# A change to a kernel

A Trainium2 kernel in raw Bass for eight cores. Each change is traced through the code before it is run; then its result is given, and at the end why.

## The inputs

From the reference program:

~~~python
kernel_name = 'mk_sandwich_d1_jaxref_1024_826f98'
def setup_inputs(seed: int = 0):
    np.random.seed(seed)
    _w = jnp.asarray
    def _L0_attn_setup():
        import math
        import jax, jax.numpy as jnp
        import numpy as np
        N_HEAD = 16
        STEP_DIM = 4
        def _make_mask(T):
            m = jnp.tril(jnp.ones((T, T), dtype=jnp.float32))
            cols = jnp.arange(T)
            keep_col = cols % STEP_DIM != STEP_DIM - 1
            return m * keep_col[None, :].astype(jnp.float32)
        key = jax.random.key(seed)
        ks = jax.random.split(key, 9)
        B, T, C = (2, 2048, 1024)
        s = 1.0 / math.sqrt(C)
        return {'x': jax.random.normal(ks[0], (B, T, C), dtype=jnp.float32), 'Wq': jax.random.normal(ks[1], (C, C), dtype=jnp.float32) * s, 'bq': jnp.zeros((C,), dtype=jnp.float32), 'Wk': jax.random.normal(ks[2], (C, C), dtype=jnp.float32) * s, 'bk': jnp.zeros((C,), dtype=jnp.float32), 'Wv': jax.random.normal(ks[3], (C, C), dtype=jnp.float32) * s, 'bv': jnp.zeros((C,), dtype=jnp.float32), 'Wp': jax.random.normal(ks[4], (C, C), dtype=jnp.float32) * s, 'bp': jnp.zeros((C,), dtype=jnp.float32)}
    _L0_attn_in = _L0_attn_setup()
    def _L0_ffn_setup():
        import jax, jax.numpy as jnp
        import numpy as np
        NUM_OPS, B, T, D = (8, 8, 512, 1024)
        key = jax.random.key(seed)
        k1, k2, k3, k4 = jax.random.split(key, 4)
        x = jax.random.normal(k1, (B, T, D), dtype=jnp.float32)
        W = jax.random.normal(k2, (NUM_OPS, D, D), dtype=jnp.float32) * 0.02
        b = jnp.zeros((NUM_OPS, D), dtype=jnp.float32)
        logits = 0.001 * jax.random.normal(k3, (NUM_OPS,), dtype=jnp.float32)
        u = jax.random.uniform(k4, (NUM_OPS,), dtype=jnp.float32, minval=1e-06, maxval=1.0 - 1e-06)
        return {'x': x, 'W': W, 'b': b, 'logits': logits, 'u': u}
    _L0_ffn_in = _L0_ffn_setup()
    _d = {
        "L0_attn_x": _L0_attn_in["x"],
        "L0_attn_Wq": _L0_attn_in["Wq"],
        "L0_attn_bq": _L0_attn_in["bq"],
        "L0_attn_Wk": _L0_attn_in["Wk"],
        "L0_attn_bk": _L0_attn_in["bk"],
        "L0_attn_Wv": _L0_attn_in["Wv"],
        "L0_attn_bv": _L0_attn_in["bv"],
        "L0_attn_Wp": _L0_attn_in["Wp"],
        "L0_attn_bp": _L0_attn_in["bp"],
        "L0_ffn_W": _L0_ffn_in["W"],
        "L0_ffn_b": _L0_ffn_in["b"],
        "L0_ffn_logits": _L0_ffn_in["logits"],
        "L0_ffn_u": _L0_ffn_in["u"],
    }
    _x0 = _d["L0_attn_x"]
    _d["L0_attn_x"] = jax.random.normal(jax.random.fold_in(jax.random.key(seed), 1), (4, 4096, 1024), dtype=_x0.dtype)
    del _x0
    return _d
~~~

## The kernel

This version passes the check below. Parts that the changes do not touch are left out, as marked.

~~~python
import numpy as np
import ml_dtypes
import concourse.bass as bass
import concourse.mybir as mybir
from concourse.bass_utils import run_bass_kernel_spmd
from concourse.bass_core_rust import IndirectOffsetOnAxis
F32 = mybir.dt.float32
BF16 = mybir.dt.bfloat16
I32 = mybir.dt.int32
AF = mybir.ActivationFunctionType
ALU = mybir.AluOpType
AX = mybir.AxisListType
B, T, C, H, D = 4, 4096, 1024, 16, 64
KT = 3072
TQ = 2048
NT = 4
# ... lines 17 to 20 left out
BAND = 86
N0 = [0, 84, 170, 256, 340, 426]
DIAG = [[0], [1], [2, 5], [3, 4]]
def host_masks(r):
    m = np.zeros((128, 6, BAND), dtype=np.float32)
    for j in range(6):
        key = 128 * j + np.arange(128)
        pos = 4 * (key // 3) + key % 3
# ... lines 29 to 58 stand in the diff
    return {"K": 1.32, "Q": 1.73, "V": 1.73, "N": 0.5, "C": 0.3, "O": 1.73, "F": 1.73}[u[0]]
# ... lines 60 to 84 left out
def post_units():
    o = [pairs([("O", s, eh) for eh in range(2)]) for s in range(16)]
    f = [pairs([("F", s, eh) for eh in range(2)]) for s in range(16)]
# ... lines 88 to 95 stand in the diff
    out = []
# ... lines 97 to 105 left out
    return sum(w for _, _, w, _ in STEPS[s][1]) / 512
# ... lines 107 to 115 left out
TILES = token_tiles()
# ... lines 117 to 125 left out
def job_us(kind, key):
# ... lines 127 to 129 left out
    if kind in ("qk", "pv"):
        s = key if kind == "qk" else key[0]
        return (0.431 if kind == "pv" and key[1] == 2 else 0.2155) * step_us(s)
# ... lines 133 to 154 stand in the diff
           ("wv", 0, 0): 45.0, ("wv", 0, 1): 50.0, ("wk", 1, 0): 57.0, ("wk", 1, 1): 64.0,
# ... lines 156 to 162 stand in the diff
        jobs[kind, key] = (engine, job_us(kind, key), LANDS.get(kind, LAG.get(engine, 0.0)) if engine == "sp" else LAG.get(engine, 0.0),
                           [a for a in after if a is not None])
# ... lines 165 to 172 left out
        what, row, _, _ = TILES[i]
# ... lines 174 to 193 left out
    for kind, part in stream:
        u, c0, c1 = part
        after = []
# ... lines 197 to 222 left out
        for v in part_units(u) if c1 == slots(u) else ():
# ... lines 224 to 250 left out
            elif v[0] == "F":
                s = v[1]
                job("dve", "fadd", v[1:], ("made", v), ("final", s - 1) if s else None)
                if v[2]:
                    job("dve", "fstat", s, ("fadd", v[1:]))
                    job("pool", "froot", s, ("fstat", s))
# ... lines 257 to 266 stand in the diff
    job("pool", "biasrow", 0, ("made", ("O", 3, 1)))
    job("pool", "biasrow", 1, ("bcol", 0), ("biasrow", 0))
    job("sp", "brow", 0, ("biasrow", 1))
    for s in range(4):
# ... lines 271 to 281 stand in the diff
            *((("evict", ("K", 2 * t, e)), ("evict", ("K", 2 * t + 1, e)), ("evict", ("Q", t, e))) if opens else ()))
        job("act", "exp", s, ("qk", s), ("exp", s - 1) if s else None, ("pv", (s - 4, 1)) if s >= 4 else None,
# ... lines 284 to 290 stand in the diff
            ("ones", 0) if opens and t == 3 else None,
            *[("evict", ("V", p[0] // 3, p[0] % 3, 0)) for p in parts if k == 0])
        if which[1:]:
# ... lines 294 to 316 stand in the diff
            jobs[kind, key][3].append((kind, before))
    return jobs, lead, fills, attention
URGENT = {"ycopy": 1.7, "evict": 1.9, "exp": -1.6, "mask": 10.3, "bound": 5.0, "cmax": 2.8, "croot": 8.8,
# ... lines 320 to 328 left out
def lay_out(jobs, lead, fills, attention):
    landed = {("token", i): x for i, x in LOADED.items()}
    landed.update({("weight", w): x for w, x in WEIGHTS.items()})
    free = {e: 0.0 for e in ("pe", "dve", "act", "pool", "sp")}
    queue = {e: [] for e in free}
    open_ = {e: {} for e in free}
    left, follow = {}, {}
    streams = [list(attention), lead + [x for f in fills for x in f]]
# ... lines 337 to 343 stand in the diff
    shape = [True]
    def settle(k):
        engine, _, _, after = jobs[k]
# ... lines 347 to 353 left out
        landed[k] = x
# ... lines 355 to 358 left out
    for k, (_, _, _, after) in jobs.items():
# ... lines 360 to 363 left out
    for k in list(jobs):
        if not left[k] and k not in landed:
# ... lines 366 to 371 stand in the diff
        t = tile[at[0]]
# ... lines 373 to 376 left out
    while total > len(landed) - len(LOADED) - len(WEIGHTS):
        best = None
        for e in open_:
            if e == "pe":
# ... lines 381 to 387 stand in the diff
                continue
            for k, x in open_[e].items():
                rank = (max(x, free[e]), x - URGENT.get(k[0], 0.0), e, k)
                if best is None or rank[:2] < best[:2]:
                    best = rank
        if best is None:
            raise ValueError("nothing can go on: " + str([s[a:a + 2] for s, a in zip(streams, at)]))
# ... lines 395 to 418 stand in the diff
    sp.append((-393.5, "consts", 1))
    sp.append((-389.5, "consts", 2))
    dve.append((-400.0, "fixed", 0))
# ... lines 422 to 440 stand in the diff
    pool.append((landed["made", ("V", 7, 2, 1)] + 0.5, "bf", 0))
    sp.append((landed["made", ("V", 7, 2, 1)] + 0.5, "biases", 0))
    return [sorted(q, key=lambda item: item[0]) for q in (pe, dve, act, pool, sp)]
PE_Q, DVE_Q, ACT_Q, POOL_Q, SP_Q = make_order()
def numbers(queue, *kinds):
    out = {}
    for _, kind, key in queue:
        if kind in kinds:
            out[key] = len(out) + 1
    return out
UNITS = [u for _, kind, part in PE_Q if kind == "unit" and part[1] == 0
         for u in (part[0][1:] if part[0][0] == "P" else part[:1])]
# ... lines 453 to 462 left out
NEGC_N = numbers(DVE_Q, "negc")
BOUND_N = {}
for _, _kind, _key in DVE_Q:
# ... lines 466 to 470 left out
def build_nc():
# ... lines 472 to 483 left out
    bf_d = nc.dram_tensor("bf", [8, C], F32, kind="ExternalInput").ap()
# ... lines 485 to 491 stand in the diff
# ... lines 492 to 509 left out
    def over(name, shape, dt, home, skip=0):
        return nc.alloc_sbuf_tensor_at(name, shape, dt, offset=place[home] + skip)
    Ksb = sb("Ksb", [128, 8, 8, 384], BF16)
    Vsb = sb("Vsb", [128, 24, 1040], BF16)
    QY = sb("QY", [128, NT, 8, 512], BF16)
    wkb = sb("wkb", [128, 8, C], BF16)
    wqb = sb("wqb", [128, 8, C], BF16)
    wvb = sb("wvb", [128, 8, C], BF16)
    Pr = sb("Pr", [128, 4, 2, 512], BF16)
    fmA = sb("fmA", [128, 8, 384], BF16)
    fmB = sb("fmB", [128, 8, 384], BF16)
    yev = [sb(f"yev{i}", [65, C], F32) for i in range(2)]
    zb = sb("zb", [64, C], F32)
    bvb = sb("bvb", [128, C], F32)
    ksq = sb("ksq", [128, 2048], BF16)
    mk = sb("mk_sb", [128, 6, BAND], BF16)
# ... lines 526 to 542 left out
    negc = sb("negc", [128, 32], F32)
    zr = sb("zr", [128, 2, 8], F32)
    zi = sb("zi", [128, 2, 8], F32)
# ... lines 546 to 554 left out
    wpb = over("wpb", [128, 8, C], BF16, "wqb")
    wfb = over("wfb", [128, 8, C], BF16, "wkb")
# ... lines 557 to 560 left out
    xr = [over(f"xr{i}", [128, C], F32, "fmA", 4096 * i) for i in range(3)] + [over("xr3", [128, C], F32, "ksq")]
    ln3 = over("ln3", [128, C], BF16, "bvb")
    ln3T = [over("ln3Ta", [128, 8, 128], BF16, "bvb", 2048), ln3Tb]
    brow = over("brow", [128, 2, C], BF16, "QY")
    bsel = over("bsel", [128, 128], BF16, "QY", 4096)
# ... lines 566 to 578 stand in the diff
# ... lines 579 to 613 left out
    s_negc = sem("s_negc")
    s_qk = sem("s_qk")
    s_exp = sem("s_exp")
    s_mask = sem("s_mask")
    s_pv = sem("s_pv")
    s_pvhalf = sem("s_pvhalf")
    s_pairhalf = sem("s_pairhalf")
    s_ycopy = sem("s_ycopy")
    s_ycopyb = sem("s_ycopyb")
    s_zrow = [sem(f"s_zrow{i}") for i in range(2)]
    s_zinv = sem("s_zinv")
    s_zout = sem("s_zout")
    s_zback = sem("s_zback")
    s_ynorm = sem("s_ynorm")
    s_res = [sem(f"s_res{i}") for i in range(4)]
# ... lines 629 to 632 left out
    s_x1 = sem("s_x1")
# ... lines 634 to 636 left out
    s_ln3 = sem("s_ln3")
    s_turn = [sem(f"s_turn{i}") for i in range(2)]
# ... lines 639 to 647 left out
    s_ot = sem("s_ot")
    s_ft = sem("s_ft")
    s_tzbn = sem("s_tzbn")
    s_tzst = sem("s_tzst")
    s_tzlog = sem("s_tzlog")
# ... lines 653 to 658 left out
    s_tln = sem("s_tln")
# ... lines 660 to 662 left out
# ... lines 663 to 668 stand in the diff
            return (s_eva, EVA_N[u]) if u in EVA_N else (s_evd, EVD_N[u])
        if u[0] == "N":
            return s_norm, NORM_N[u]
        if u[0] == "C":
            return s_cmax, CMAX_N[u[1:]]
        return (s_zadd, ZADD_N[u[1:]]) if u[0] == "O" else (s_fadd, FADD_N[u[1:]])
    def fm_view(i):
        _, _, slot, col = TILES[i]
# ... lines 677 to 681 left out
    def tensor_engine():
        PE = nc.tensor
# ... lines 684 to 759 left out
        def unit(part):
# ... lines 761 to 780 left out
            else:
                _, n0, h = u
                a, b = (0, 8) if h == 2 else (4 * h, 4 * h + 4)
                PE.wait_ge(s_bnd, BOUND_N[n0, h] + (4 if h == 2 else 3))
                mm = PE.matmul(ps[:, a:b], cbf[:, 32:160], prodm[:, a:b], start=True, stop=True)
# ... lines 786 to 793 stand in the diff
            for c, n0, w, off in parts:
# ... lines 795 to 800 left out
        def qk_ready(t, e):
            for u in (("K", 2 * t), ("K", 2 * t + 1), ("Q", t)):
                for last in (e - 1, e):
                    ev_sem, ev_n = evicted((*u, last))
# ... lines 805 to 815 stand in the diff
                    PE.wait_ge(s_fixed, 4)
                if k > 0:
                    PE.wait_ge(s_ycopy, k)
                    PE.wait_ge(s_ycopyb, k)
            if masked(s):
                PE.wait_ge(s_mask, MASK_N[s])
            else:
# ... lines 823 to 830 stand in the diff
                pv_ready(s)
            for i, (c, n0, w, off) in enumerate(parts):
                stop = ends and i == len(parts) - 1
                if part == 2:
                    for hd in range(2):
# ... lines 836 to 842 stand in the diff
                    h = 2 * hp + hd
# ... lines 844 to 893 stand in the diff
        for _, kind, key in PE_Q:
# ... lines 895 to 898 left out
            elif kind == "qk":
# ... lines 900 to 907 stand in the diff
        V = nc.vector
# ... lines 909 to 987 left out
            V.tensor_scalar(out=cc[:, a:b], in0=pj[UNIT_N["C", n, which] % 2][:, a:b], scalar1=1e-12, scalar2=None,
                            op0=ALU.max).then_inc(s_cmax, 1)
# ... lines 990 to 995 left out
        def select():
# ... lines 997 to 1008 left out
            V.tensor_scalar(out=gsc[:, 18:19], in0=gsc[:, 17:18], scalar1=-1024.0, scalar2=8192.0,
                            op0=ALU.mult, op1=ALU.add).then_inc(s_sel, 1)
            V.tensor_scalar(out=gidx[:], in0=gsc[:, 17:18], scalar1=-1.0, scalar2=8.0,
                            op0=ALU.mult, op1=ALU.add).then_inc(s_sel, 1)
            V.wait_ge(s_sel, 6)
# ... lines 1014 to 1032 stand in the diff
            if u == ("O", 0, 0):
# ... lines 1034 to 1085 left out
        def final(s):
# ... lines 1087 to 1090 left out
            V.scalar_tensor_tensor(out=sml[:, s % 4, 1:2], in0=st[:, 12:13], scalar=st[:, 15:16],
                                   in1=sml[:, s % 4, 0:1], op0=ALU.mult, op1=ALU.add).then_inc(s_fin, 1)
        def finish(s):
            x = xr[s % 4]
            V.wait_ge(s_fin, 2 * s + 2)
# ... lines 1096 to 1109 stand in the diff
            V.scalar_tensor_tensor(out=x, in0=tail_ps[j], scalar=st[:, 15:16], in1=x,
                                   op0=ALU.mult, op1=ALU.add).then_inc(s_tx, 1)
            V.tensor_tensor(out=st[:, 48:49], in0=st[:, 12:13], in1=st[:, 15:16], op=ALU.mult).then_inc(s_tx, 1)
# ... lines 1113 to 1117 left out
            V.wait_ge(s_txst, 2 * j + 1)
# ... lines 1119 to 1132 stand in the diff
                V.scalar_tensor_tensor(out=half, in0=tail_ps[j][:, eh, :], scalar=tst[:, j, 47:48], in1=half,
                                       op0=ALU.mult, op1=ALU.add).then_inc(s_tfin, 1)
        for _, kind, key in DVE_Q:
# ... lines 1136 to 1195 left out
    def scalar_engine():
        A = nc.scalar
# ... lines 1198 to 1220 left out
        def croot(key):
# ... lines 1222 to 1225 left out
            A.activation(out=cc[:, a:b], in_=cc[:, a:b], func=AF.Exp, scale=0.5, bias=cst[:, 1:2]).then_inc(s_croot, 1)
# ... lines 1227 to 1253 stand in the diff
            A.wait_ge(s_txlog, j + 1)
            A.activation(out=st[:, 31:32], in_=st[:, 30:31], func=AF.Exp, scale=-0.5).then_inc(s_txroot, 1)
# ... lines 1256 to 1270 stand in the diff
            A.wait_ge(s_tflog, j + 1)
            A.activation(out=st[:, 47:48], in_=st[:, 46:47], func=AF.Exp, scale=-0.5).then_inc(s_tfroot, 1)
            A.wait_ge(s_tfroot, 3 * j + 1)
            A.activation(out=st[:, 51:52], in_=st[:, 44:45], func=AF.Identity, bias=st[:, 48:49],
                         scale=st[:, 47:48]).then_inc(s_tfroot, 1)
# ... lines 1276 to 1282 stand in the diff
                A.wait_ge(s_tfin, 2 * j + eh + 1)
                A.activation(out=half, in_=half, func=AF.Identity, bias=tst[:, j, 52:53],
                             scale=1.0).then_inc(s_tdone, 1)
        for _, kind, key in ACT_Q:
# ... lines 1287 to 1305 left out
            elif kind == "ycopyb":
                ycopyb(key)
# ... lines 1308 to 1322 stand in the diff
# ... lines 1323 to 1327 left out
    def pool_engine():
        G = nc.gpsimd
# ... lines 1330 to 1350 left out
        def x1root(s):
            G.wait_ge(s_xstat, s + 1)
            root(xst[:, s % 2, :], s_xroot)
        def froot(s):
# ... lines 1355 to 1368 stand in the diff
            G.dma_start(out=wpb[:, 4 * h:4 * h + 4, :],
# ... lines 1370 to 1385 left out
        for _, kind, key in POOL_Q:
# ... lines 1387 to 1407 left out
            elif kind == "wp":
                G.wait_ge(s_unit, UNIT_N["Q", 3, 7])
                load_rows(0)
                load_rows(1)
# ... lines 1412 to 1418 stand in the diff
            else:
                G.wait_ge(s_unit, UNIT_N["V", 7, 2, 1])
                G.indirect_dma_start(out=bfb[:], out_offset=None, in_=bf_d,
                                     in_offset=IndirectOffsetOnAxis(gidx[:, 0:1], 0)).then_inc(s_bf, 16)
    def sync_engine():
        S = nc.sync
# ... lines 1425 to 1446 left out
        for _, kind, key in SP_Q:
# ... lines 1448 to 1460 left out
# ... lines 1461 to 1476 stand in the diff
                S.wait_ge(s_bf, 16)
                S.dma_start(out=bcol[:, 1, :], in_=bfb[0:1, :]).then_inc(s_bcol, 16)
# ... lines 1479 to 1486 left out
            elif kind == "resid":
                if key == 0:
                    S.wait_ge(s_unit, UNIT_N["V", 7, 2, 1])
                if key >= 4:
# ... lines 1491 to 1516 stand in the diff
# ... lines 1517 to 1564 left out
~~~

## The check

Each version is built for the chip and then run in the instruction-level simulator with its race detector on. The run must end, and the outputs must be finite and agree with the reference within bounds. A version can fail by a data race, a semaphore race, a deadlock, NaN or inf, wrong values, a read of memory that it has not written, or a refusal by the build. The simulator fills memory that was never written with NaN and refuses most reads of bytes that still belong to an earlier tile.

## Change 1, to the kernel above

~~~diff
--- before.py
+++ after.py
@@ -29,30 +29,45 @@
         query = 2 * (N0[j] + np.arange(BAND)) + r
         m[:, j, :] = pos[:, None] <= query[None, :]
     return np.ascontiguousarray(m.reshape(128, 6 * BAND))
-def steps_of(t):
-    full = [[(c, 0, 512, 0)] for c in range(6 * t)]
-    diag = []
-    for js in DIAG:
-        off, parts = 0, []
-        for j in js:
-            parts.append((6 * t + j, N0[j], 512 - N0[j], off))
-            off += 512 - N0[j]
-        diag.append(parts)
-    return full + diag
+PASSES = [(t, hp, 0, 512) for t in range(NT) for hp in range(8)][:-1] + [
+    (3, 7, 0, 256), (3, 7, 256, 384), (3, 7, 384, 512)]
+def width(k):
+    return PASSES[k][3] - PASSES[k][2]
+def steps_of(t, q0, q1):
+    if q1 - q0 == 512:
+        blocks = [[c] for c in range(6 * t)] + [[6 * t + j for j in js] for js in DIAG]
+        first = [[(c, N0[c - 6 * t] if c >= 6 * t else 0) for c in cs] for cs in blocks]
+        blocks = [[(c, n0, 512 - n0) for c, n0 in cs] for cs in first]
+    else:
+        blocks = [[]]
+        for c in range(6 * t + 6):
+            n0 = max(q0, N0[c - 6 * t] if c >= 6 * t else 0)
+            if n0 < q1:
+                if sum(w for _, _, w in blocks[-1]) + q1 - n0 > 512:
+                    blocks.append([])
+                blocks[-1].append((c, n0, q1 - n0))
+    return [[(c, n0, w, sum(v for _, _, v in cs[:i])) for i, (c, n0, w) in enumerate(cs)] for cs in blocks]
 STEPS = []
 FIRST, LAST = [], []
-for _t in range(NT):
-    for _hp in range(8):
-        FIRST.append(len(STEPS) // 2)
-        STEPS += [(8 * _t + _hp, parts) for parts in steps_of(_t)]
-        LAST.append(len(STEPS) // 2 - 1)
-NP = len(STEPS) // 2
+for _k, (_t, _hp, _q0, _q1) in enumerate(PASSES):
+    FIRST.append(len(STEPS))
+    STEPS += [(_k, parts) for parts in steps_of(_t, _q0, _q1)]
+    LAST.append(len(STEPS) - 1)
+NS = len(STEPS)
 BASE = [FIRST[8 * t] for t in range(NT)]
-COUNT = [LAST[8 * t + 7] + 1 - FIRST[8 * t] for t in range(NT)]
-TAIL = [12, 13, 14, 15]
+TAIL = [14, 15]
+def bands(s):
+    k, parts = STEPS[s]
+    out = []
+    for c, n0, w, off in parts:
+        j = c - 6 * PASSES[k][0]
+        if j >= 0:
+            lo, hi = max(n0, N0[j]), min(n0 + w, N0[j] + BAND)
+            if lo < hi:
+                out.append((j, lo - N0[j], hi - N0[j], off + lo - n0))
+    return out
 def masked(s):
-    k, parts = STEPS[s]
-    return parts[0][0] >= 6 * (k // 8)
+    return bool(bands(s))
 def unit_us(u):
     if u[0] == "P":
         return 2 * unit_us(u[1])
@@ -88,8 +103,7 @@
     mid = o[0] + o[1]
     for s in range(2, 12):
         mid += o[s] + f[s - 2]
-    mid += f[10] + f[11]
-    return mid
+    return mid + f[10] + f[11] + o[12] + o[13] + f[12] + f[13]
 def part_units(u):
     return u[1:] if u[0] == "P" else (u,)
 def pieces(units):
@@ -133,22 +147,27 @@
     if kind == "exp":
         return 0.16 + 0.854 * step_us(key)
     if kind == "mask":
-        return 0.47 * len(STEPS[key][1])
+        return sum(0.2 + 0.0031 * (b - a) for _, a, b, _ in bands(key))
     if kind == "evict":
         return {"V": 0.61, "K": 0.5, "Q": 0.6}[key[0]]
     if kind == "square":
         return 0.88 if key[1] == "K" else 1.13
     if kind == "norm":
         return 0.48 if key[1] == "K" else 0.6
+    if kind in ("ycopy", "ycopyb", "ynorm"):
+        w = width(key[0] if kind == "ynorm" else key)
+        return {"ycopy": 0.61, "ycopyb": 0.5, "ynorm": 0.61}[kind] - 0.001 * (512 - w)
     return {"turnin": 0.45, "stats": 1.51, "apply": 0.74, "rstd": 0.92 if kind == "rstd" and key >= 10 else 0.6,
             "feature": 1.25 if kind == "feature" and key >= 10 else 0.93, "token": 0.4,
-            "bound": 0.8, "cmax": 0.16, "croot": 0.55, "negc": 0.2, "ycopy": 0.61, "ycopyb": 0.5, "zrow": 0.5, "zinv": 0.15,
-            "zout": 0.35, "zback": 0.5, "ynorm": 0.61, "zadd": 0.6, "zstat": 1.51, "zroot": 0.9, "x1": 1.27, "xstat": 1.51,
+            "bound": 0.8, "cmax": 0.16, "croot": 0.55, "negc": 0.2, "zrow": 0.5, "zinv": 0.15,
+            "zout": 0.35, "zback": 0.5, "zadd": 0.6, "zstat": 1.51, "zroot": 0.9, "x1": 1.27, "xstat": 1.51,
             "x1root": 0.9, "ln3": 0.74, "turn": 1.25, "fadd": 0.6, "fstat": 1.51, "froot": 0.9, "final": 1.34,
             "finish": 0.68, "store": 0.4, "resid": 0.4, "ones": 0.2, "load": 0.6, "wf": 1.0, "bcol": 0.9,
-            "biasrow": 2.0, "brow": 3.0}[kind]
+            "biasrow": 2.0, "brow": 3.0, "tailb": 3.5, "taile": 0.43, "tailf": 3.9, "tailz": 1.65, "tailzroot": 0.6,
+            "tailx": 3.3, "tailln": 2.3, "tailturn": 0.4, "tailfs": 1.65, "tailfroot": 1.2, "taillast": 1.55,
+            "tailout": 1.3, "tailstore": 0.6}[kind]
 LANDS = {"token": 9.0, "feature": 3.2, "zrow": 5.3, "zout": 1.5, "zback": 6.0, "turn": 2.3, "store": 2.3,
-         "resid": 6.2, "bcol": 3.0}
+         "resid": 6.2, "bcol": 3.0, "tailturn": 2.3, "tailstore": 2.3}
 LAG = {"pe": 0.37, "dve": 0.3, "act": 0.26, "pool": 0.17, "sp": 0.2}
 LOADED = {0: 7.2, 1: 8.7, 2: 12.4, 3: 15.8, 4: 18.4, 5: 20.6, 6: 28.0, 7: 31.0, 8: 34.0, 9: 37.0}
 WEIGHTS = {("wk", 0, 0): 14.0, ("wk", 0, 1): 22.0, ("wq", 0, 0): 31.0, ("wq", 0, 1): 40.0,
@@ -156,7 +175,8 @@
            ("wq", 1, 0): 69.0, ("wq", 1, 1): 74.0, ("wv", 1, 0): 79.0, ("wv", 1, 1): 84.0}
 LOADS = list(WEIGHTS)
 IN_TURN = ("token", "stats", "rstd", "apply", "feature", "ycopy", "ycopyb", "zrow", "zinv", "zout", "zback", "ynorm", "zstat",
-           "zroot", "x1", "xstat", "x1root", "ln3", "turn", "fstat", "froot", "final", "finish", "store", "resid")
+           "zroot", "x1", "xstat", "x1root", "ln3", "turn", "fstat", "froot", "final", "finish", "store", "resid", "tailz",
+           "tailzroot", "tailx", "tailln", "tailturn", "tailfs", "tailfroot", "taillast", "tailout", "tailstore")
 def jobs_of():
     jobs = {}
     def job(engine, kind, key, *after):
@@ -257,10 +277,11 @@
                     job("dve", "final", s, ("froot", s))
                     job("dve", "finish", s, ("final", s))
                     job("sp", "store", s, ("finish", s))
-                    job("sp", "resid", s + 4, ("store", s))
+                    if s < 12:
+                        job("sp", "resid", s + 4, ("store", s))
     for i in range(2, 12):
         job("pool", "load", i, ("weight", LOADS[i - 2]), ("load", i - 1) if i > 2 else None)
-    first = 2 * BASE[3]
+    first = BASE[3]
     for c in range(8):
         job("pool", "wf", c, ("made", ("K", 7, 7)), ("exp", first - 24 + 5 * c))
     job("sp", "bcol", 0, ("made", ("O", 3, 1)))
@@ -271,11 +292,11 @@
         job("sp", "resid", s, ("made", ("V", 7, 2, 1)))
     job("dve", "ones", 0, ("apply", 39))
     attention = []
-    for s in range(2 * NP):
+    for s in range(NS):
         k, parts = STEPS[s]
-        t, hp = k // 8, k % 8
-        new = s == 2 * FIRST[k]
-        opens = new and (hp == 0 or k == 4)
+        t, hp, q0, _ = PASSES[k]
+        new = s == FIRST[k]
+        opens = new and ((hp, q0) == (0, 0) or k == 4)
         half = hp // 4 if t == 0 else 2
         e = 3 if k == 0 else 7
         job("pe", "qk", s, ("exp", s - 2) if s >= 2 else None,
@@ -284,7 +305,7 @@
             ("negc", (t, half)) if opens else None)
         if masked(s):
             job("pool", "mask", s, ("exp", s), ("load", 5), ("mask", s - 1) if s and masked(s - 1) else None)
-        which = (0, 1) if s + 3 < 2 * NP else (2,)
+        which = (0, 1) if s + 3 < NS else (2,)
         job("pe", "pv", (s, which[0]), ("mask" if masked(s) else "exp", s), ("ycopy", k - 1) if new and k else None,
             ("ycopyb", k - 1) if new and k else None,
             ("evict", ("V", 2 * t + 1, 2, 1)) if opens and k else None,
@@ -294,23 +315,37 @@
             job("pe", "pv", (s, 1), ("pv", (s, 0)))
         if s < 3:
             attention.append(("qk", s))
-    for s in range(2 * NP):
-        if s + 3 < 2 * NP:
+    for s in range(NS):
+        if s + 3 < NS:
             attention += [("pv", (s, 0)), ("qk", s + 3), ("pv", (s, 1))]
         else:
             attention.append(("pv", (s, 2)))
-    for k in range(32):
-        last = 2 * LAST[k] + 1
-        summed = ("pv", (last, 1 if last + 3 < 2 * NP else 2))
+    for k in range(len(PASSES)):
+        last = LAST[k]
+        summed = ("pv", (last, 1 if last + 3 < NS else 2))
         job("dve", "ycopy", k, summed, ("ynorm", (k - 2, 1)) if k >= 2 else None)
         job("act", "ycopyb", k, summed, ("ynorm", (k - 2, 1)) if k >= 2 else None)
-        by = "sp" if k < 31 else "act"
+        by = "sp" if k < len(PASSES) - 1 else "act"
         job(by, "zrow", k, ("ycopy", k), ("ycopyb", k))
         job("dve", "zinv", k, ("zrow", k))
         job(by, "zout", k, ("zinv", k))
         job(by, "zback", k, ("zout", k), ("ynorm", (k - 1, 1)) if k else None)
         for hd in range(2):
             job("dve", "ynorm", (k, hd), ("zback", k))
+    for s in TAIL:
+        job("pe", "tailb", s, ("exp", NS - 16 + s), ("ynorm", (30, 1)), ("brow", 0))
+        job("pe", "taile", s, ("tailb", s), ("ynorm", (s + 18, 1)))
+        job("dve", "tailz", s, ("taile", s))
+        job("act", "tailzroot", s, ("tailz", s))
+        job("dve", "tailx", s, ("tailzroot", s), ("resid", s))
+        job("act", "tailln", s, ("tailx", s))
+        job("sp", "tailturn", s, ("tailln", s))
+        job("pe", "tailf", s, ("tailturn", s))
+        job("dve", "tailfs", s, ("tailf", s))
+        job("act", "tailfroot", s, ("tailfs", s))
+        job("dve", "taillast", s, ("tailfroot", s))
+        job("act", "tailout", s, ("taillast", s))
+        job("sp", "tailstore", s, ("tailout", s))
     for kind in IN_TURN:
         keys = sorted(key for name, key in jobs if name == kind)
         for before, key in zip(keys, keys[1:]):
@@ -337,7 +372,7 @@
     at = [0, 0]
     size = [len(f) for f in fills]
     gone = [len(lead) + sum(size[:t]) for t in range(5)]
-    tile = [STEPS[x[1] if x[0] == "qk" else x[1][0]][0] // 8 for x in attention]
+    tile = [PASSES[STEPS[x[1] if x[0] == "qk" else x[1][0]][0]][0] for x in attention]
     steps = [tile.count(t) for t in range(NT)]
     past = [sum(steps[:t]) for t in range(NT)]
     total = len(jobs)
@@ -366,6 +401,12 @@
             settle(k)
     def next_pe():
         heads = [streams[i][at[i]] if at[i] < len(streams[i]) else None for i in range(2)]
+        if heads[0] is None:
+            ends = [(max(x, free["pe"]), 2, k) for k, x in open_["pe"].items() if k[0][:4] == "tail"]
+            f = heads[1]
+            if f in open_["pe"]:
+                ends.append((max(open_["pe"][f], free["pe"]), 1, f))
+            return min(ends) if ends else None
         a, f = [None if h is None or h not in open_["pe"] else max(open_["pe"][h], free["pe"]) for h in heads]
         if a is None or f is None:
             return None if a is None and f is None else (f, 1) if a is None else (a, 0)
@@ -381,7 +422,7 @@
                 pick = next_pe()
                 if pick is None:
                     continue
-                rank = (pick[0], 0.0, e, streams[pick[1]][at[pick[1]]])
+                rank = (pick[0], 0.0, e, streams[pick[1]][at[pick[1]]] if pick[1] < 2 else pick[2])
                 if best is None or rank[:2] < best[:2]:
                     best = rank
                     which = pick[1]
@@ -395,24 +436,21 @@
         x, _, e, k = best
         _, us, lag, _ = jobs[k]
         if e == "pe":
-            wide = k[0] == "turnin" or k == ("pv", 2) or (k[0] == "unit" and k[1][0][0] != "P")
+            wide = (k[0] in ("turnin", "tailb", "taile", "tailf") or (k[0] == "pv" and k[1][1] == 2)
+                    or (k[0] == "unit" and k[1][0][0] != "P"))
             us += SWITCH * (wide != shape[0])
             shape[0] = wide
         del open_[e][k]
         queue[e].append((x, *k))
         free[e] = x + us
         land(k, x + us + lag)
-        if e == "pe":
+        if e == "pe" and which < 2:
             at[which] += 1
     return queue, landed
 def make_order():
     jobs, lead, fills, attention = jobs_of()
     queue, landed = lay_out(jobs, lead, fills, attention)
     pe, dve, act, pool, sp = [queue[e] for e in ("pe", "dve", "act", "pool", "sp")]
-    over = max(landed["pv", (2 * NP - 1, 2)], landed["finish", 11] - 13.0)
-    for i, s in enumerate(TAIL):
-        pe.append((over + 20.0 + 0.1 * i, "tailo", s))
-        pe.append((over + 30.0 + 0.1 * i, "tailf", s))
     sp.append((-400.0, "consts", 0))
     for i in range(10):
         sp.append((-399.0 + i, "token", i))
@@ -422,19 +460,6 @@
     act.append((-400.0, "warm", 0))
     act.append((LOADED[9] + 5.0, "gumbel", 0))
     dve.append((LOADED[9] + 14.0, "select", 0))
-    at = over + 13.5
-    z_at, x_at, f_at, last_at = [0.0, 1.4, 5.2, 9.0], [2.8, 6.6, 10.4, 12.8], [15.2, 18.6, 22.0, 26.0], [17.4, 21.0, 24.5, 28.3]
-    for j, s in enumerate(TAIL):
-        dve.append((at + z_at[j], "tailz", s))
-        act.append((at + z_at[j] + 1.4, "tailzroot", s))
-        dve.append((at + x_at[j], "tailx", s))
-        act.append((at + x_at[j] + 2.4, "tailln", s))
-        sp.append((at + x_at[j] + 4.5, "turn", s))
-        dve.append((at + f_at[j], "tailfs", s))
-        act.append((at + f_at[j] + 1.4, "tailfroot", s))
-        dve.append((at + last_at[j], "taillast", s))
-        act.append((at + last_at[j] + 0.6, "tailout", s))
-        sp.append((at + last_at[j] + 1.2, "tailstore", s))
     pool.append((-400.0, "load", 0))
     pool.append((-399.0, "load", 1))
     pool.append((landed["made", ("Q", 3, 7)] + 0.5, "wp", 0))
@@ -485,7 +510,7 @@
     lu_d = nc.dram_tensor("lu", [1, 16], F32, kind="ExternalInput").ap()
     mk_d = nc.dram_tensor("mk", [128, 6 * BAND], F32, kind="ExternalInput").ap()
     out_d = nc.dram_tensor("out", [TQ, C], F32, kind="ExternalOutput").ap()
-    zscr_d = nc.dram_tensor("zscr", [32, C], F32, kind="Internal").ap()
+    zscr_d = nc.dram_tensor("zscr", [len(PASSES), C], F32, kind="Internal").ap()
     part = np.arange(128)
     sel_c = np.zeros((128, 32), dtype=ml_dtypes.bfloat16)
     sel_c[0:64, 0:16] = 1.0
@@ -566,13 +591,14 @@
     tst = over("tst", [128, 4, 64], F32, "QY", 4608)
     bcol = over("bcol", [128, 2, 8], F32, "QY", 5632)
     bpart = over("bpart", [128, 3, 2, 8], BF16, "QY", 5696)
-    ln3t = [ln3, over("ln3t", [128, C], BF16, "wvb", 8192)]
+    ln3s = [over(f"ln3s{j}", [128, C], BF16, "QY", 8192 + 2048 * j) for j in range(2)]
+    ln3sT = [over(f"ln3sT{j}", [128, 8, 128], BF16, "QY", 12288 + 2048 * j) for j in range(2)]
     fm = [fmA, fmB, fmQ]
     sps = [nc.alloc_psum_tensor(f"sps{i}", [128, 2, 512], F32) for i in range(2)]
     yab = nc.alloc_psum_tensor("yab", [128, 1024], F32)
     pjs = nc.alloc_psum_tensor("pj", [128, 2, 512], F32)
     pj = [pjs[:, i, :] for i in range(2)]
-    tail_ps = [pjs[:], sps[0][:], sps[1][:], yab[:].rearrange("p (a f) -> p a f", a=2)]
+    tail_ps = [sps[(NS + j) % 2][:] for j in range(2)]
     def sem(name):
         return nc.alloc_semaphore(name=name)
     s_lead = [sem(f"s_lead{i}") for i in range(10)]
@@ -663,6 +689,7 @@
     s_tfroot = sem("s_tfroot")
     s_tfin = sem("s_tfin")
     s_tdone = sem("s_tdone")
+    s_tturn = [sem(f"s_tturn{j}") for j in range(2)]
     s_out = [sem(f"s_out{i}") for i in range(4)]
     def evicted(u):
         if u[0] in "KQV":
@@ -786,8 +813,8 @@
             mm.then_inc(s_unit, 1)
         def qk(s):
             k, parts = STEPS[s]
-            t, hp = k // 8, k % 8
-            if s == 2 * FIRST[k] and (hp == 0 or k == 4):
+            t, hp, _, _ = PASSES[k]
+            if s == FIRST[k] and (hp == 0 or k == 4):
                 qk_ready(t, 3 if k == 0 else 7)
             if s >= 2:
                 PE.wait_ge(s_exp, s - 1)
@@ -805,11 +832,11 @@
                     PE.wait_ge(ev_sem, ev_n)
         def pv_ready(s):
             k, parts = STEPS[s]
-            t, hp = k // 8, k % 8
+            t, hp, _, _ = PASSES[k]
             if k == 0:
                 for c, _, _, _ in parts:
                     PE.wait_ge(s_evd, EVD_N["V", c // 3, c % 3, 0])
-            if s == 2 * FIRST[k]:
+            if s == FIRST[k]:
                 if k == 4 or (k and hp == 0):
                     PE.wait_ge(s_evd, EVD_N["V", 2 * t + 1, 2, 1])
                 if t == 3 and hp == 0:
@@ -823,8 +850,8 @@
                 PE.wait_ge(s_exp, s + 1)
         def pv(s, part):
             k, parts = STEPS[s]
-            hp = k % 8
-            begins, ends = s == 2 * FIRST[k], s == 2 * LAST[k] + 1
+            hp = PASSES[k][1]
+            begins, ends = s == FIRST[k], s == LAST[k]
             if part == 1:
                 PE.wait_ge(s_pvhalf, s + 1)
             else:
@@ -836,7 +863,7 @@
                         h = 2 * hp + hd
                         mm = PE.matmul(yab[0:65, 512 * hd + n0:512 * hd + n0 + w],
                                        Vsb[:, c, 65 * h:65 * h + 65], Pr[:, s % 4, hd, off:off + w],
-                                       start=begins, stop=stop)
+                                       start=(begins and i == 0), stop=stop)
                     continue
                 for row in range(2):
                     hd = row ^ part ^ (s % 2)
@@ -844,50 +871,34 @@
                     mm = PE.matmul(yab[0:65, 512 * hd + n0:512 * hd + n0 + w],
                                    Vsb[64 * row:64 * row + 64, c, 65 * h:65 * h + 65],
                                    Pr[64 * row:64 * row + 64, s % 4, hd, off:off + w],
-                                   start=(begins and part == 0), stop=(stop and part == 1),
+                                   start=(begins and part == 0 and i == 0), stop=(stop and part == 1),
                                    tile_position=(64 * row, 0))
             mm.then_inc(s_pv if part > 0 else s_pvhalf, 1)
-        def tail_begin(s, eh):
-            bank = tail_ps[s - 12][:, eh, :]
-            PE.matmul(bank, bsel[:], brow[:, 0, 512 * eh:512 * eh + 512], start=True, stop=False)
-            for c in range(7):
-                PE.matmul(bank, QY[:, 3, c, 128 * (s - 12):128 * (s - 11)],
-                          wpb[:, c, 512 * eh:512 * eh + 512], start=False, stop=False)
-        def tail_end(s, eh):
-            PE.matmul(tail_ps[s - 12][:, eh, :], QY[:, 3, 7, 128 * (s - 12):128 * (s - 11)],
-                      wpb[:, 7, 512 * eh:512 * eh + 512], start=False, stop=True).then_inc(s_ot, 1)
-        def tail_o(s):
-            if s == 12:
+        def tail_begin(s):
+            j = s - 14
+            if s == 14:
                 PE.wait_ge(s_brow, 96)
                 PE.wait_ge(s_ynorm, 62)
-                for u in UNITS[-2:]:
-                    ev_sem, ev_n = evicted(u)
-                    PE.wait_ge(ev_sem, ev_n)
-            if s == 13:
-                PE.wait_ge(s_exp, 2 * NP - 1)
-            if s == 14:
-                PE.wait_ge(s_exp, 2 * NP)
-            if s == 15:
-                PE.wait_ge(s_ycopy, 32)
-                PE.wait_ge(s_ycopyb, 32)
-            tail_begin(s, 0)
-            if s < 15:
-                tail_begin(s, 1)
-            else:
-                PE.wait_ge(s_ynorm, 64)
-                for r in (12, 13, 14):
-                    tail_end(r, 0)
-                    tail_end(r, 1)
-                tail_end(15, 0)
-                tail_begin(15, 1)
-                tail_end(15, 1)
+            PE.wait_ge(s_exp, NS - 1 + j)
+            for eh in range(2):
+                bank = tail_ps[j][:, eh, :]
+                PE.matmul(bank, bsel[:], brow[:, 0, 512 * eh:512 * eh + 512], start=True, stop=False)
+                for c in range(7):
+                    PE.matmul(bank, QY[:, 3, c, 128 * (s - 12):128 * (s - 11)],
+                              wpb[:, c, 512 * eh:512 * eh + 512], start=False, stop=False)
+        def tail_end(s):
+            PE.wait_ge(s_ynorm, 2 * (s + 19))
+            for eh in range(2):
+                PE.matmul(tail_ps[s - 14][:, eh, :], QY[:, 3, 7, 128 * (s - 12):128 * (s - 11)],
+                          wpb[:, 7, 512 * eh:512 * eh + 512], start=False, stop=True).then_inc(s_ot, 1)
         def tail_f(s):
-            PE.wait_ge(s_turn[s % 2], 16 * (s // 2 + 1))
+            j = s - 14
+            PE.wait_ge(s_tturn[j], 16)
             for eh in range(2):
-                bank = tail_ps[s - 12][:, eh, :]
+                bank = tail_ps[j][:, eh, :]
                 PE.matmul(bank, bsel[:], brow[:, 1, 512 * eh:512 * eh + 512], start=True, stop=False)
                 for c in range(8):
-                    mm = PE.matmul(bank, ln3T[s % 2][:, c, :], wfb[:, c, 512 * eh:512 * eh + 512],
+                    mm = PE.matmul(bank, ln3sT[j][:, c, :], wfb[:, c, 512 * eh:512 * eh + 512],
                                    start=False, stop=(c == 7))
                 mm.then_inc(s_ft, 1)
         PE.wait_ge(s_cbf, 16)
@@ -900,8 +911,10 @@
                 qk(key)
             elif kind == "pv":
                 pv(*key)
-            elif kind == "tailo":
-                tail_o(key)
+            elif kind == "tailb":
+                tail_begin(key)
+            elif kind == "taile":
+                tail_end(key)
             else:
                 tail_f(key)
     def vector_engine():
@@ -1014,19 +1027,22 @@
             V.tensor_scalar(out=gcol[:], in0=cfs[:, 8:16], scalar1=gsc[:, 18:19], scalar2=None,
                             op0=ALU.add).then_inc(s_sel, 1)
         def ycopy(k):
-            V.wait_ge(s_pv, 2 * LAST[k] + 2)
+            _, _, q0, q1 = PASSES[k]
+            V.wait_ge(s_pv, LAST[k] + 1)
             if k >= 2:
                 V.wait_ge(s_ynorm, 2 * k - 2)
-            V.tensor_copy(out=yev[k % 2][:, 0:512], in_=yab[0:65, 0:512]).then_inc(s_ycopy, 1)
+            V.tensor_copy(out=yev[k % 2][:, 0:q1 - q0], in_=yab[0:65, q0:q1]).then_inc(s_ycopy, 1)
         def zinv(k):
             V.wait_ge(s_zrow[k % 2], 16 * (k // 2 + 1))
-            V.reciprocal(out=zi[:, k % 2, :], in_=zr[:, k % 2, :]).then_inc(s_zinv, 1)
+            n = width(k) // 64
+            V.reciprocal(out=zi[:, k % 2, 0:n], in_=zr[:, k % 2, 0:n]).then_inc(s_zinv, 1)
         def ynorm(key):
             k, hd = key
-            t, hp = k // 8, k % 8
+            t, hp, q0, q1 = PASSES[k]
+            a, b = (q1 - q0) * hd, (q1 - q0) * (hd + 1)
             V.wait_ge(s_zback, 16 * (k + 1))
-            V.tensor_tensor(out=QY[64 * hd:64 * hd + 64, t, hp, :], in0=yev[k % 2][0:64, 512 * hd:512 * hd + 512],
-                            in1=zb[:, 512 * hd:512 * hd + 512], op=ALU.mult).then_inc(s_ynorm, 1)
+            V.tensor_tensor(out=QY[64 * hd:64 * hd + 64, t, hp, q0:q1], in0=yev[k % 2][0:64, a:b],
+                            in1=zb[:, a:b], op=ALU.mult).then_inc(s_ynorm, 1)
         def zadd(key):
             s, eh = key
             u = ("O", s, eh)
@@ -1096,14 +1112,14 @@
             V.tensor_scalar(out=x[:], in0=x[:], scalar1=sml[:, s % 4, 1:2], scalar2=None,
                             op0=ALU.subtract).then_inc(s_done, 1)
         def tail_z(s):
-            j = s - 12
+            j = s - 14
             for eh in range(2):
                 V.wait_ge(s_ot, 2 * j + eh + 1)
                 V.bn_stats(out=tst[:, j, 6 * eh:6 * eh + 6], in_=tail_ps[j][:, eh, :]).then_inc(s_tzbn, 1)
             V.wait_ge(s_tzbn, 2 * j + 2)
             V.bn_aggr(out=tst[:, j, 12:14], in_=tst[:, j, 0:12]).then_inc(s_tzst, 1)
         def tail_x(s):
-            j = s - 12
+            j = s - 14
             x, st = xr[s % 4][:].rearrange("p (a f) -> p a f", a=2), tst[:, j, :]
             V.wait_ge(s_tzroot, j + 1)
             V.wait_ge(s_res[s % 4], 16 * (s // 4 + 1))
@@ -1119,14 +1135,14 @@
             V.tensor_scalar(out=st[:, 49:50], in0=st[:, 28:29], scalar1=-1.0, scalar2=None,
                             op0=ALU.mult).then_inc(s_txst, 1)
         def tail_fs(s):
-            j = s - 12
+            j = s - 14
             for eh in range(2):
                 V.wait_ge(s_ft, 2 * j + eh + 1)
                 V.bn_stats(out=tst[:, j, 32 + 6 * eh:38 + 6 * eh], in_=tail_ps[j][:, eh, :]).then_inc(s_tfbn, 1)
             V.wait_ge(s_tfbn, 2 * j + 2)
             V.bn_aggr(out=tst[:, j, 44:46], in_=tst[:, j, 32:44]).then_inc(s_tfst, 1)
         def tail_last(s):
-            j, x = s - 12, xr[s % 4]
+            j, x = s - 14, xr[s % 4]
             V.wait_ge(s_tfroot, 3 * j + 1)
             for eh in range(2):
                 half = x[:, 512 * eh:512 * eh + 512]
@@ -1227,27 +1243,30 @@
         def exp(s):
             k, parts = STEPS[s]
             wide = sum(w for _, _, w, _ in parts)
-            if s == 2 * FIRST[k] and (k % 8 == 0 or k == 4):
-                A.wait_ge(s_negc, NEGC_N[k // 8, k // 4 if k < 8 else 2])
+            t, hp, _, _ = PASSES[k]
+            if s == FIRST[k] and (hp == 0 or k == 4):
+                A.wait_ge(s_negc, NEGC_N[t, hp // 4 if t == 0 else 2])
             A.wait_ge(s_qk, s + 1)
             if s >= 4:
                 A.wait_ge(s_pv, s - 3)
             A.activation(out=Pr[:, s % 4, :, 0:wide], in_=sps[s % 2][:, :, 0:wide], func=AF.Exp,
-                         bias=negc[:, k:k + 1], scale=0.125).then_inc(s_exp, 1)
+                         bias=negc[:, 8 * t + hp:8 * t + hp + 1], scale=0.125).then_inc(s_exp, 1)
         def ycopyb(k):
-            A.wait_ge(s_pv, 2 * LAST[k] + 2)
+            _, _, q0, q1 = PASSES[k]
+            A.wait_ge(s_pv, LAST[k] + 1)
             if k >= 2:
                 A.wait_ge(s_ynorm, 2 * k - 2)
-            A.activation(out=yev[k % 2][:, 512:1024], in_=yab[0:65, 512:1024], func=AF.Copy).then_inc(s_ycopyb, 1)
+            A.activation(out=yev[k % 2][:, q1 - q0:2 * (q1 - q0)], in_=yab[0:65, 512 + q0:512 + q1],
+                         func=AF.Copy).then_inc(s_ycopyb, 1)
         def tail_zroot(s):
-            st = tst[:, s - 12, :]
-            A.wait_ge(s_tzst, s - 11)
+            st = tst[:, s - 14, :]
+            A.wait_ge(s_tzst, s - 13)
             A.activation(out=st[:, 14:15], in_=st[:, 13:14], func=AF.Ln, bias=cst[:, 0:1],
                          scale=1.0).then_inc(s_tzlog, 1)
-            A.wait_ge(s_tzlog, s - 11)
+            A.wait_ge(s_tzlog, s - 13)
             A.activation(out=st[:, 15:16], in_=st[:, 14:15], func=AF.Exp, scale=-0.5).then_inc(s_tzroot, 1)
         def tail_ln(s):
-            j, st = s - 12, tst[:, s - 12, :]
+            j, st = s - 14, tst[:, s - 14, :]
             A.wait_ge(s_txst, 2 * j + 2)
             A.activation(out=st[:, 30:31], in_=st[:, 29:30], func=AF.Ln, bias=cst[:, 0:1],
                          scale=1.0).then_inc(s_txlog, 1)
@@ -1256,15 +1275,11 @@
             A.wait_ge(s_txroot, 2 * j + 1)
             A.activation(out=st[:, 50:51], in_=st[:, 49:50], func=AF.Identity,
                          scale=st[:, 31:32]).then_inc(s_txroot, 1)
-            if s == 13:
-                A.wait_ge(s_x1, 23)
-            else:
-                A.wait_ge(s_turn[(s - 2) % 2 if s > 12 else 1], 16 * (6 if s == 12 else (s - 2) // 2 + 1))
             A.wait_ge(s_txroot, 2 * j + 2)
-            A.activation(out=ln3t[s % 2][:], in_=xr[s % 4][:], func=AF.Identity, bias=st[:, 50:51],
+            A.activation(out=ln3s[j][:], in_=xr[s % 4][:], func=AF.Identity, bias=st[:, 50:51],
                          scale=st[:, 31:32]).then_inc(s_tln, 1)
         def tail_froot(s):
-            j, st = s - 12, tst[:, s - 12, :]
+            j, st = s - 14, tst[:, s - 14, :]
             A.wait_ge(s_tfst, j + 1)
             A.activation(out=st[:, 46:47], in_=st[:, 45:46], func=AF.Ln, bias=cst[:, 0:1],
                          scale=1.0).then_inc(s_tflog, 1)
@@ -1276,7 +1291,7 @@
             A.wait_ge(s_tfroot, 3 * j + 2)
             A.activation(out=st[:, 52:53], in_=st[:, 51:52], func=AF.Identity, scale=-1.0).then_inc(s_tfroot, 1)
         def tail_out(s):
-            j, x = s - 12, xr[s % 4]
+            j, x = s - 14, xr[s % 4]
             A.wait_ge(s_tfroot, 3 * j + 3)
             for eh in range(2):
                 half = x[:, 512 * eh:512 * eh + 512]
@@ -1308,15 +1323,17 @@
             elif kind == "zrow":
                 A.wait_ge(s_ycopy, key + 1)
                 A.wait_ge(s_ycopyb, key + 1)
-                A.dma_start(out=zr[:, key % 2, :], in_=yev[key % 2][64:65, :]).then_inc(s_zrow[key % 2], 16)
+                A.dma_start(out=zr[:, key % 2, 0:width(key) // 64], in_=yev[key % 2][64:65, 0:2 * width(key)]
+                            ).then_inc(s_zrow[key % 2], 16)
             elif kind == "zout":
                 A.wait_ge(s_zinv, key + 1)
-                A.dma_start(out=zscr_d[key].rearrange("(p f) -> p f", p=128),
-                            in_=zi[:, key % 2, :]).then_inc(s_zout, 16)
+                A.dma_start(out=zscr_d[key, 0:2 * width(key)].rearrange("(p f) -> p f", p=128),
+                            in_=zi[:, key % 2, 0:width(key) // 64]).then_inc(s_zout, 16)
             elif kind == "zback":
                 A.wait_ge(s_zout, 16 * (key + 1))
                 A.wait_ge(s_ynorm, 2 * key)
-                A.dma_start(out=zb[:], in_=zscr_d[key].partition_broadcast(64)).then_inc(s_zback, 16)
+                A.dma_start(out=zb[:, 0:2 * width(key)], in_=zscr_d[key, 0:2 * width(key)].partition_broadcast(64)
+                            ).then_inc(s_zback, 16)
             elif kind == "tailzroot":
                 tail_zroot(key)
             elif kind == "tailln":
@@ -1355,14 +1372,12 @@
             G.wait_ge(s_fstat, s + 1)
             root(fst[:, s % 2, :], s_froot)
         def mask(s):
-            k, parts = STEPS[s]
             if s == 0:
                 G.wait_ge(s_mk, 16)
             G.wait_ge(s_exp, s + 1)
-            for i, (c, _, _, off) in enumerate(parts):
-                j = c - 6 * (k // 8)
-                view = Pr[:, s % 4, :, off:off + BAND]
-                op = G.tensor_tensor(out=view, in0=view, in1=mk[:, j:j + 1, :].broadcast_to([128, 2, BAND]),
+            for j, a, b, off in bands(s):
+                view = Pr[:, s % 4, :, off:off + b - a]
+                op = G.tensor_tensor(out=view, in0=view, in1=mk[:, j:j + 1, a:b].broadcast_to([128, 2, b - a]),
                                      op=ALU.mult)
             op.then_inc(s_mask, 1)
         def load_rows(h):
@@ -1412,7 +1427,7 @@
             elif kind == "wf":
                 G.wait_ge(s_sel, 8)
                 G.wait_ge(s_unit, UNIT_N["K", 7, 7])
-                G.wait_ge(s_exp, 2 * BASE[3] - 23 + 5 * key)
+                G.wait_ge(s_exp, BASE[3] - 23 + 5 * key)
                 G.indirect_dma_start(out=wfb[:, key, :], out_offset=None, in_=wf_d,
                                      in_offset=IndirectOffsetOnAxis(gcol[:, key:key + 1], 0)
                                      ).then_inc(s_wf[key], 16)
@@ -1461,16 +1476,18 @@
             elif kind == "zrow":
                 S.wait_ge(s_ycopy, key + 1)
                 S.wait_ge(s_ycopyb, key + 1)
-                S.dma_start(out=zr[:, key % 2, :], in_=yev[key % 2][64:65, :]).then_inc(s_zrow[key % 2], 16)
+                S.dma_start(out=zr[:, key % 2, 0:width(key) // 64], in_=yev[key % 2][64:65, 0:2 * width(key)]
+                            ).then_inc(s_zrow[key % 2], 16)
             elif kind == "zout":
                 S.wait_ge(s_zinv, key + 1)
-                S.dma_start(out=zscr_d[key].rearrange("(p f) -> p f", p=128),
-                            in_=zi[:, key % 2, :]).then_inc(s_zout, 16)
+                S.dma_start(out=zscr_d[key, 0:2 * width(key)].rearrange("(p f) -> p f", p=128),
+                            in_=zi[:, key % 2, 0:width(key) // 64]).then_inc(s_zout, 16)
             elif kind == "zback":
                 S.wait_ge(s_zout, 16 * (key + 1))
                 if key > 0:
                     S.wait_ge(s_ynorm, 2 * key)
-                S.dma_start(out=zb[:], in_=zscr_d[key].partition_broadcast(64)).then_inc(s_zback, 16)
+                S.dma_start(out=zb[:, 0:2 * width(key)], in_=zscr_d[key, 0:2 * width(key)].partition_broadcast(64)
+                            ).then_inc(s_zback, 16)
             elif kind == "bcol":
                 S.wait_ge(s_unit, UNIT_N["O", 3, 1])
                 S.dma_start(out=bcol[:, 0, :], in_=bp_d[0].rearrange("(p f) -> p f", p=128)).then_inc(s_bcol, 16)
@@ -1491,26 +1508,23 @@
                     S.wait_ge(s_out[key % 4], 16 * (key // 4))
                 S.dma_start(out=xr[key % 4][:], in_=xq_d[128 * key:128 * key + 128, :]).then_inc(s_res[key % 4], 16)
             elif kind == "turn":
-                if key < 12:
-                    S.wait_ge(s_ln3, key + 1)
-                else:
-                    S.wait_ge(s_tln, key - 11)
-                if key >= 14:
-                    S.wait_ge(s_ft, 2 * (key - 13))
-                elif key >= 2:
+                S.wait_ge(s_ln3, key + 1)
+                if key >= 2:
                     S.wait_ge(s_unit, UNIT_N["F", key - 2, 1])
-                staged = ln3 if key < 12 else ln3t[key % 2]
-                S.dma_start(out=ln3T[key % 2][:], in_=staged[:], transpose=True).then_inc(s_turn[key % 2], 16)
+                S.dma_start(out=ln3T[key % 2][:], in_=ln3[:], transpose=True).then_inc(s_turn[key % 2], 16)
+            elif kind == "tailturn":
+                S.wait_ge(s_tln, key - 13)
+                S.dma_start(out=ln3sT[key - 14][:], in_=ln3s[key - 14][:], transpose=True).then_inc(s_tturn[key - 14], 16)
             elif kind == "tailstore":
                 for eh in range(2):
-                    S.wait_ge(s_tdone, 2 * (key - 12) + eh + 1)
+                    S.wait_ge(s_tdone, 2 * (key - 14) + eh + 1)
                     S.dma_start(out=out_d[128 * key:128 * key + 128, 512 * eh:512 * eh + 512],
                                 in_=xr[key % 4][:, 512 * eh:512 * eh + 512]).then_inc(s_out[key % 4], 16)
             else:
                 S.wait_ge(s_done, key + 1)
                 S.dma_start(out=out_d[128 * key:128 * key + 128, :], in_=xr[key % 4][:]).then_inc(s_out[key % 4], 16)
         for i in range(4):
-            S.wait_ge(s_out[i], 80)
+            S.wait_ge(s_out[i], 64 if i < 2 else 80)
     tensor_engine()
     vector_engine()
     scalar_engine()
~~~

### Trace

1. The diff in order.
- `PASSES`, `width`, `steps_of`, `STEPS`, `FIRST`, `LAST`, `NS`, `bands`, `masked`: head pair 7 of tile 3 is split into query ranges 0:256, 256:384 and 384:512. Steps are counted singly.
- `TAIL` becomes [14, 15]; `post_units` takes O/F 12 and 13.
- `job_us`, `LANDS`, `IN_TURN`, `jobs_of`, `lay_out`, `make_order`: tail work is scheduled as jobs.
- `zscr` grows; `ln3s`/`ln3sT` alias QY; `tail_ps` is `sps`; `s_tturn` is new.
- PE: `qk`, `pv` start flag, `tail_begin`/`tail_end`/`tail_f`.
- DVE and ACT: `ycopy`, `ycopyb`, `zinv`, `ynorm` take widths; tail indices use s-14; waits on `s_turn`/`s_x1` go.
- Pool: `mask` by bands. SP and ACT: `zrow`, `zout`, `zback` widths, `tailturn`, final `s_out` counts.

2. Steps by hand. Full passes have 6t+4 steps (4, 10, 16, 22), so `BASE` = 0, 32, 112, 240, equal to the old `2 * BASE`. Pass 31 (0:256): c 0..17 in nine pairs, then [18, 19] (256+172=428), then [20] (86): 11 steps, 394..404. Pass 32 (256:384): four blocks of four, [16..19], [20, 21, 22] (128+128+44=300): 405..410. Pass 33: four blocks, [16..19], [20..23] (128*3+86=470): 411..416. `NS` = 417. All fit 512 columns.

3. Are the masks complete? Pass 31: j=0 at off 0, j=1 at 256, j=2 at 0, each 0:86. Pass 32: j=3 0:86 at off 128, j=4 0:44 at off 256. Pass 33: j=4 44:86 at off 256, j=5 0:86 at off 384. Every column of each band is taken once. `op` is always bound, because `masked` is `bool(bands(s))`.

4. Do two parts of one step restart the sum? In step 394 both parts write columns 0:256. `start=(begins and part == 0 and i == 0)` starts each head's bank once, then adds. The Trainium skill's PSUM page says `first_mm` clears bits over the whole bank. Pass 32's start clears bits under pass 31's columns, but `PE.wait_ge(s_ycopy, k)` and `s_ycopyb` come first. Row and bank: s=413 part 1 sends row 0 to hd 0, and s+1 part 0 sends row 0 to (s+1)%2, the same bank, so an odd `FIRST` is harmless.

5. Does Y overwrite live Q? `ynorm` of pass 31 writes `QY[..., 3, 7, 0:256]`; passes 32 and 33 cover 256:384 and 384:512. The qk body is left out, but its parts carry those columns. Disjoint.

6. The new tail. `tail_ps[0]` = sps[1], read by exp 415; `wait_ge(s_exp, NS - 1 + j)` = 416 covers it. j=1: sps[0], 417, covers exp 416. `tail_begin` needs head pairs 0..6 of tile 3: passes 24..30, `s_ynorm` 62. `tail_end` 14 waits 66 (pass 32, columns 256:384) and 15 waits 68. O 12 and 13 read columns 0:256, which 64 covers; that wait is in omitted lines.

7. `ln3s` and `ln3sT` take QY bytes 8192..16384, tile 1, after `bpart` ends at 5792. Tile 1's readers are O 4..7 on PE. ACT writes `ln3s` only after `s_ot`, incremented by later PE matmuls that complete in program order. Each `ln3sT[j]` is used once. `tail_f` rewrites `tail_ps[j]` after `s_tturn`, which follows `s_tln`, `s_txst` and the DVE reads.

8. Stores: i=0 and 1 get four stores, 64; i=2 and 3 get three plus two halves, 80. The final waits match. `resid` stops at 15 by `if s < 12`.

9. Width-reduced reciprocal path: 2*256 elements give [128, 4], `width // 64` = 4; 128 gives 2. `yev` holds heads at 0:w and w:2w, and `ynorm` reads the same. `ycopy` k waits `s_ynorm` 2k-2, so `yev[k%2]`, `zr` and `zi` are free.

10. Now the single counter `s_zout`. zback k waits `s_zout` >= 16*(k+1). On SP that holds where zback k precedes zout k+1 in the queue. The last pass is issued by ACT: `by = "sp" if k < len(PASSES) - 1 else "act"`. So zout 32 and zback 32 are on SP, and zout 33 on ACT. What orders zout 33 after zback 32's wait?

11. ACT's zout 33 waits `s_zinv` >= 34. zinv 33 waits for zrow 33, which waits for ycopy and ycopyb 33, each of which waits `s_ynorm` >= 64, i.e. pass 31 only. That gives zback 31 complete, not zout 32. A likely other route is DVE queue order: ynorm 32 (which waits zback 32) placed before zinv 33.

12. Layout estimate, with pass 31's sum landed at 0. Taking step_us as the printed `sum/512`, an exp is about 1.0 us. zrow 31 starts near 1 and lands 6.8; zout 31 lands near 9.1; zback 31 lands near 15.6; ynorm 31 near 16.6. Pass 32 ends near 7, so zrow 32 lands near 14, zout 32 near 16, and zback 32 starts at 16.6, after ynorm 31, and lands 6.5 later, near 23. Pass 33 ends near 14; ycopy 33 follows ynorm 31, landing near 17.4. zrow on ACT uses only `LAG` 0.26, because `LANDS` applies to "sp", so zinv 33 is laid out near 18.2.

13. So zinv 33 precedes ynorm 32 in DVE's queue unless passes 32 and 33 together take some 21 us instead of about 14. Filler units on PE could slow them, but only by a large factor. In the earlier version the last pass had 22 steps, longer than the roughly 17 us chain, so ynorm of the previous pass came before the last zinv and closed this order.

14. Result: SP's `S.wait_ge(s_zout, 16 * (key + 1))` with key 32 waits 528. zout 32 and zout 33, on two queues, are unordered. The skill's DMA page states that two DMAs in flight sharing one semaphore let partial increments of the second fill the count of the first. The wait for 528 can thus be met by a mix. Does a tail instruction on ACT close it? `tailz` 14 needs `taile` 14, which needs `s_ynorm` 66, later than zinv 33. Nothing printed does.

15. The other shared counters: `s_zback` 33 is issued after `s_ynorm` 66, hence after zback 32; `s_zrow` is split by parity and zrow 33 follows ynorm 31. zout 32 is laid out after zback 31 (about 14 against 9) on SP. These close. No wait cycle appears: each wait of the pass chain points to an earlier job of its own pass or to an earlier pass.

16. Weighing: arithmetic, masks, PSUM and the tail buffers hold. The remaining fault is `s_zout`: with short final passes on two DMA queues, its wait can be met by different increments. The race detector is where it would show. The uncertainty is the layout estimate. Forecast: a semaphore race on `s_zout`.

Verdict before the run: it fails with a semaphore race (chance of passing: 30 in 100).

### Result

The version failed with a semaphore race.

~~~text
SemaphoreRace: Activation (I-11094) increments semaphore 179:s_zout from 528 to 544 and is not ordered after SP (I-12373)'s wait for it >= 528, which can be met by SP (I-12372) (incremented it to 528) and also by this update: on hardware the wait may pass after either.
~~~

## Trying a fix

Steps 10, 11 and 14 found this: SP I-12373 is zback 32 waiting for 528, I-12372 is zout 32, and Activation I-11094 is zout 33, raising 528 to 544. Splitting s_zout by parity orders each increment after its semaphore's previous wait, whatever the queue layout.

~~~diff
--- before.py
+++ after.py
@@ -649,5 +649,5 @@
     s_zrow = [sem(f"s_zrow{i}") for i in range(2)]
     s_zinv = sem("s_zinv")
-    s_zout = sem("s_zout")
+    s_zout = [sem(f"s_zout{i}") for i in range(2)]
     s_zback = sem("s_zback")
     s_ynorm = sem("s_ynorm")
@@ -1329,7 +1329,7 @@
                 A.wait_ge(s_zinv, key + 1)
                 A.dma_start(out=zscr_d[key, 0:2 * width(key)].rearrange("(p f) -> p f", p=128),
-                            in_=zi[:, key % 2, 0:width(key) // 64]).then_inc(s_zout, 16)
+                            in_=zi[:, key % 2, 0:width(key) // 64]).then_inc(s_zout[key % 2], 16)
             elif kind == "zback":
-                A.wait_ge(s_zout, 16 * (key + 1))
+                A.wait_ge(s_zout[key % 2], 16 * (key // 2 + 1))
                 A.wait_ge(s_ynorm, 2 * key)
                 A.dma_start(out=zb[:, 0:2 * width(key)], in_=zscr_d[key, 0:2 * width(key)].partition_broadcast(64)
@@ -1482,7 +1482,7 @@
                 S.wait_ge(s_zinv, key + 1)
                 S.dma_start(out=zscr_d[key, 0:2 * width(key)].rearrange("(p f) -> p f", p=128),
-                            in_=zi[:, key % 2, 0:width(key) // 64]).then_inc(s_zout, 16)
+                            in_=zi[:, key % 2, 0:width(key) // 64]).then_inc(s_zout[key % 2], 16)
             elif kind == "zback":
-                S.wait_ge(s_zout, 16 * (key + 1))
+                S.wait_ge(s_zout[key % 2], 16 * (key // 2 + 1))
                 if key > 0:
                     S.wait_ge(s_ynorm, 2 * key)
~~~

Passes 32 and 33 each wait for 272 on their own semaphore. Pass 33's copy waits for ynorm 31, which follows zback 31 and its wait, so zout 33 cannot enter that earlier count; the same chain holds for every pair two passes apart. The patch adds one semaphore, and a left-out use of s_zout would break the build. A fault in the new tail could still have been hidden, but the printed buffers and counts agree. Chance of passing: 82 in 100.

The patched version passed the check.

The run confirms that the printed and left-out lines agree with a split `s_zout`, in the simulator only, as the patched version was not run on a chip. The patch cures the fault: with one semaphore per parity, the waits on `s_ynorm` that were already there order pass k+2's increment after pass k's wait. It gives up one semaphore and adds no wait. The printed lines show no other place to mend.

## Why change 1 failed

The deciding rule: for a wait for at least a count that DMAs raise, such as `s_zout` here, an increment that it did not count is safe only when ordered after the wait or after the increments that the wait counted. The Trainium skill's DMA page adds that two in-flight DMAs sharing one semaphore can fill one another's count. On a chip zback 32 could then read row 32 of `zscr` before it has fully landed; how often is not measured.

The kernel before the change shared the counter in the same way, with `by = "sp" if k < 31 else "act"`. There DVE queue order likely protected it: ynorm 30, which waits for zback 30, would have stood before zinv 31. The generated queues are not printed.

The trace in hindsight. Steps 10, 11 and 14 decided it and hold.

Step 4 is false in its example: `which = (0, 1) if s + 3 < NS else (2,)` gives step 414 part 2 over all 128 rows, because 414 + 3 = 417 is not below `NS`, so step 414 has no part 0. Its rule holds between steps that have both parts, such as 404 and 405, or 410 and 411, so its conclusion about an odd `FIRST` stands.

Steps 12 and 13, the claim in step 14 that `taile` 14 needs something "later than zinv 33", and the placing of zout 32 after zback 31 in step 15 rest on a timing estimate, since the generated queues are not printed. Step 5 rests on a qk body and step 6 on an O wait that are left out.

The failing result settles that nothing in the unprinted queues orders zout 33 after zback 32's wait. The patched version passed, so in the simulator the remaining counters, masks and tail buffers of steps 3 to 9 and 15 raised no fault.

To carry over. When attention passes are shortened and the last one issues its DMAs from another queue, check for each semaphore shared by both queues that the last increment is ordered after the earlier pass's wait, or after the increments that this wait counted; an order that came only from the generated queue order of another engine may be gone.
